# A change to a kernel

A Trainium2 kernel in raw Bass. Each change is traced through the code before it is run; then its result is given, and at the end why.

## The inputs

From the reference program:

~~~python
kernel_name = 'mk_rec_standalone_d1_rec_r8_16b425'
_drawn_inputs = setup_inputs
def setup_inputs(seed: int=0):
    np.random.seed(seed)
    _w = jnp.asarray
    def _rec_inputs():
        import jax
        import jax.numpy as jnp
        _rk = jax.random.key(seed)
        r_input = jax.random.randint(jax.random.fold_in(_rk, 1), (512, 200), 78, 199964, jnp.int32)
        return r_input
    r_input = _rec_inputs()
    def _L0_rec_setup():
        import jax, jax.numpy as jnp
        import numpy as np
        NTOKEN = 25000
        NINP = 64
        def gcn_conv(x, W, b, row, col, num_nodes):
            h = x @ W
            loop = jnp.arange(num_nodes, dtype=row.dtype)
            row_sl = jnp.concatenate([row, loop])
            col_sl = jnp.concatenate([col, loop])
            deg = jax.ops.segment_sum(jnp.ones_like(col_sl, dtype=h.dtype), col_sl, num_segments=num_nodes)
            dinv = jax.lax.rsqrt(jnp.maximum(deg, 1.0))
            norm = dinv[row_sl] * dinv[col_sl]
            msg = h[row_sl] * norm[:, None]
            out = jax.ops.segment_sum(msg, col_sl, num_segments=num_nodes)
            return out + b
        key = jax.random.key(seed)
        k1, k2, k3, k4, k5, k6, k7 = jax.random.split(key, 7)
        B, L, E = (64, 200, 250000)
        inp = jax.random.randint(k1, (B, L), 0, NTOKEN, dtype=jnp.int64 if jax.config.jax_enable_x64 else jnp.int32)
        input_timestamp = jax.random.randint(k2, (B, L), 0, 37500)
        input_id = jax.random.randint(k3, (B,), 0, NTOKEN)
        edge_index = jax.random.randint(k4, (2, E), 0, NTOKEN)
        emb = jax.random.normal(k5, (NTOKEN, NINP), dtype=jnp.float32) * np.sqrt(2.0 / (NTOKEN + NINP))
        emb = emb.at[0].set(0.0)
        W1 = jax.random.normal(k6, (NINP, 2 * NINP), dtype=jnp.float32) * np.sqrt(2.0 / (3 * NINP))
        b1 = jnp.zeros((2 * NINP,), dtype=jnp.float32)
        W2 = jax.random.normal(k7, (2 * NINP, NINP), dtype=jnp.float32) * np.sqrt(2.0 / (3 * NINP))
        b2 = jnp.zeros((NINP,), dtype=jnp.float32)
        return {'input': inp, 'input_timestamp': input_timestamp, 'input_id': input_id, 'edge_index': edge_index, 'emb': emb, 'W1': W1, 'b1': b1, 'W2': W2, 'b2': b2}
    _L0_rec_all = _L0_rec_setup()
    _L0_rec_in = {k: v for k, v in _L0_rec_all.items() if k in ('input_timestamp', 'input_id', 'edge_index', 'emb', 'W1', 'b1', 'W2', 'b2')}
    del _L0_rec_all
    return {'r_input': r_input, 'L0_rec_input_timestamp': _L0_rec_in['input_timestamp'], 'L0_rec_input_id': _L0_rec_in['input_id'], 'L0_rec_edge_index': _L0_rec_in['edge_index'], 'L0_rec_emb': _L0_rec_in['emb'], 'L0_rec_W1': _L0_rec_in['W1'], 'L0_rec_b1': _L0_rec_in['b1'], 'L0_rec_W2': _L0_rec_in['W2'], 'L0_rec_b2': _L0_rec_in['b2']}
def setup_inputs(seed=0):
    import zlib
    import numpy as np
    out = dict(_drawn_inputs(seed))
    spreads = {'L0_rec_b1': (0.0, 0.1), 'L0_rec_b2': (0.0, 0.1)}
    factors = {'L0_rec_emb': 8.0, 'L0_rec_W1': 8.0}
    for name, (base, spread) in spreads.items():
        noise = np.random.default_rng([zlib.crc32(name.encode()), seed]).standard_normal(out[name].shape)
        drawn = base * np.exp(spread * noise) if base else spread * noise
        out[name] = jnp.asarray(drawn.astype(out[name].dtype))
    for name, factor in factors.items():
        out[name] = (out[name] * factor).astype(out[name].dtype)
    return out
~~~

## The kernel

This version passes the check below. Parts that the changes do not touch are left out, as marked.

~~~python
from contextlib import ExitStack
import concourse.bass as bass
from concourse import mybir
F32 = mybir.dt.float32
BF16 = mybir.dt.bfloat16
F16 = mybir.dt.float16
I32 = mybir.dt.int32
U8 = mybir.dt.uint8
U16 = mybir.dt.uint16
ALU = mybir.AluOpType
ACT = mybir.ActivationFunctionType
AX = mybir.AxisListType
P = 128
NODES, FEAT, HID, EDGES = 25000, 64, 128, 250000
LOOKUPS = 512 * 200
NT = -(-NODES // P)
BT = 2
NB = NT // BT
BN = BT * P
ET = 4
EN = ET * P
VP = 4
RW = 512
EP = 125
EC = EDGES // EP
W8 = 8
SORTED = (24, 32, 32, 32, 40, 40, 50)
CHUNKS = len(SORTED)
SORT0 = [sum(SORTED[:c]) for c in range(CHUNKS)]
BATCHED = sum(SORTED)
TILES = [-(-n * W8 * EP // P) for n in SORTED]
GBS = [-(-t // W8) for t in TILES]
GB0 = [sum(GBS[:c]) for c in range(CHUNKS)]
GATHERS = sum(GBS)
VBS = [-(-(t + NB - 1) // W8) for t in TILES]
VB0 = [sum(VBS[:c]) for c in range(CHUNKS)]
BATCHES = sum(VBS)
GT = max(TILES)
WIDTH = [n * W8 for n in VBS]
CV = max(WIDTH)
LAG = (W8 - 1 + NB - 1) // W8
RINGB = 16
RINGT = RINGB * W8
RECIPROCAL = (1 << 18) // RINGT + 1
SLOTS = NB * W8
RANKS = SLOTS // 2
CODE = 4096
HALF = CODE // 2
NIBBLE = 16
SPLIT = 112
OUT_TILES = LOOKUPS // P
OUT_GROUP = 20
OUT_GROUPS = OUT_TILES // OUT_GROUP
OUT_SLOTS = 8
GROUPS = NT // ET
HALF8 = W8 // 2
CREDIT = 2
VISIT_CREDIT = 2 * W8 // 4
ADD_CREDIT = 2 * W8
TRING = 8
RING = 2 * W8
LATE_ADDS = (4, 5, 6, 7)
BEHIND = W8 + len(LATE_ADDS)
FIRST_ALONE = 6
VISITS_AFTER = (0, 4, 8, 10, 8, 8, 12)
ALONE = sum(SORTED[1:]) - FIRST_ALONE + sum(VISITS_AFTER)
UNIT = 4
UNITS = -(-NB // UNIT)
SPAN = 8
FEW = SPAN - 1
SCALED = 14
ON_ACT = (2, 5, 7)
ON_DVE = W8 - len(ON_ACT)
LOW = 2 * P
HIGH = NT // 2
HROW = LOW + 1 + W8
HBUF = 4
HISTW = HBUF * W8 * (HROW + 1) // 2
BY_SIGN = 3
BY_ONEHOT = W8 - BY_SIGN
SHARE = 4
SIGNS = SPAN * BY_SIGN - 1
NOWHERE = 600.0
MARK = 1 << 16
assert NT % ET == 0 and CV <= RW and BATCHED * W8 == EC and GROUPS % 2 and NB == HIGH and BN == LOW and NT % SCALED == 0
assert all(n % SPAN == 0 for n in SORTED[:-1]) and all(n % 2 == 0 for n in SORTED + VISITS_AFTER) and FIRST_ALONE % 2 == 0
assert ALONE <= VB0[CHUNKS - 1] and ALONE + GROUPS <= BATCHES and NB // 2 % 2 and UNITS * SPAN <= SORT0[CHUNKS - 1]
assert OUT_GROUPS * OUT_GROUP == OUT_TILES and OUT_SLOTS * OUT_GROUP <= NT and TRING == W8 and SHARE == HALF8
assert P * NT // NIBBLE + 1 <= HALF and NIBBLE * LOW == CODE and RANKS <= 512 and W8 % SHARE == 0 and HBUF * HIGH <= 2 * NT
assert all(t * RECIPROCAL >> 18 == t // RINGT for t in range(GATHERS * W8)) and GATHERS * W8 * RECIPROCAL < 1 << 23
assert HISTW <= RINGT * FEAT and RINGT <= P and GATHERS * P < 1 << 15
assert CV * P < MARK and MARK // P % RW == 0 and CV <= P * VP and SLOTS + (VP + 4) * NB <= 4 * CV
def dve_rank(k):
    return k - sum(m < k for m in ON_ACT)
def chunk_of(n):
    return max(c for c in range(CHUNKS) if GB0[c] <= n)
def real_tiles(n):
    c = chunk_of(n)
    return min(W8, TILES[c] - (n - GB0[c]) * W8)
def span_parts(c):
    first, end = SORT0[c] // SPAN, (SORT0[c] + SORTED[c]) // SPAN
    cuts = [first] + [x for x in (UNITS - 1, UNITS) if first < x < end] + [end]
    return list(zip(cuts, cuts[1:]))
def unit_block(u):
    return min(u * (UNIT // BT), NB // 2 - UNIT // BT)
def build(nc, r_input, edge_index, embT, W1T, b1, W2, b2, out):
    with ExitStack() as ctx:
        def sb(name, shape, dt):
            return ctx.enter_context(nc.sbuf_tensor(name, shape, dt))
        def sem(name):
            return ctx.enter_context(nc.semaphore(name))
        table = [nc.dram_tensor(f"table{r}", [P * NT, FEAT], F32).ap() for r in range(2)]
        lookup = nc.dram_tensor("lookup", [P * NT + P, FEAT], F32).ap()
        visits_dram = nc.dram_tensor("visits_dram", [2, CHUNKS, P * VP], I32).ap()
        counts_dram = nc.dram_tensor("counts_dram", [CHUNKS, SLOTS], U16).ap()
        acc = sb("acc", [P, NT, FEAT], F32)
        RINGW = RINGT * FEAT
        scratch = sb("scratch", [P, RINGW + 3 * EC], I32)
        rows, cols = (acc[:, a:a + 32, :].bitcast(I32).rearrange("p t f -> p (t f)")[:, 0:EC] for a in (32, 64))
        row_base = acc[:, 96:128, :].bitcast(I32).rearrange("p t f -> p (t f)")[:, 0:EC]
        low_byte, high_byte = (cols.bitcast(U8).rearrange("p (e b) -> p e b", b=4)[:, :, b] for b in range(2))
        digit_i = [scratch[:, RINGW + k * EC:RINGW + (k + 1) * EC] for k in range(2)]
        digit = [d.bitcast(F32) for d in digit_i]
        edge_hi = scratch[:, RINGW + 2 * EC:RINGW + 3 * EC].bitcast(F16)
        ramp = sb("ramp", [P, RW], F16)
        order = sb("order", [P, BN], F16)
        zeros = sb("zeros", [P, 512], F16)
        ones = sb("ones", [P, P], F16)
        before = sb("before", [P, P], BF16)
        after = sb("after", [P, P], BF16)
        itself = sb("itself", [P, P], BF16)
        hi_onehot = sb("hi_onehot", [P, 2, W8, NT], F16)
        lo_rows = scratch[:, 0:HISTW].bitcast(F16).rearrange("p (b j n) -> p b j n", b=HBUF, j=W8)
        hi_rows = hi_onehot[:, :, :, :].rearrange("p b j n -> p (b j n)")[:, 0:HBUF * W8 * HIGH].rearrange("p (b j n) -> p b j n", b=HBUF, j=W8)
        lo_onehot = sb("lo_onehot", [P, 2, W8, P], F16)
        late = sb("late", [P, TRING * CV + 2 * W8 * P + 2 * RING * BN], F16)
        edge_lo = late[:, 0:2 * EC]
        lo_half = late[:, 2 * EC:4 * EC].bitcast(F32)
        emb_sb = late[:, 4 * EC:4 * EC + 4 * UNIT * P // BT].bitcast(F32)
        b1_sb = sb("b1_sb", [HID, 1], F32)
        b2_rep = sb("b2_rep", [P, FEAT], F32)
        w12 = sb("w12", [P, 2 * FEAT], F32)
        c_rep = sb("c_rep", [P, FEAT], F32)
        deg = sb("deg", [P, NT], F32)
        dinv = sb("dinv", [P, NT], F32)
        dtmp = sb("dtmp", [P, NT], F32)
        seed = sb("seed", [P, CHUNKS, SLOTS], U16)
        dec_all = sb("dec", [P, 4 * CV], F32)
        dec = [dec_all[:, k * CV:(k + 1) * CV] for k in range(2)]
        dec_i = [dec_all[:, k * CV:(k + 1) * CV].bitcast(I32) for k in range(2, 4)]
        running = dec_all[:, 0:SLOTS]
        ended = dec_all[:, SLOTS:SLOTS + VP * NB].rearrange("p (k n) -> p k n", k=VP)
        tot, endt = (dec_all[:, SLOTS + (VP + k) * NB:SLOTS + (VP + k + 1) * NB] for k in range(2))
        tot_i, low = (dec_all[:, SLOTS + (VP + k) * NB:SLOTS + (VP + k + 1) * NB].bitcast(I32) for k in range(2, 4))
        visit_no_i = sb("visit_no_i", [P, VP], I32)
        visit_no = sb("visit_no", [P, VP], F32)
        blk_f = sb("blk_f", [P, VP], F32)
        tile_of = sb("tile_of", [P, CHUNKS, VP], F32)
        tile_of_ring = sb("tile_of_ring", [P, VP], F32)
        tile_i = sb("tile_i", [P, VP], I32)
        visit_at = sb("visit_at", [P, 2, CHUNKS * VP], I32)
        ends_batch = sb("ends_batch", [P, 1], F32)
        ends = sb("ends", [P, NB], I32)
        visits = sb("visits", [2, BATCHES * W8], I32)
        blk_onehot = sb("blk_onehot", [P, W8, NB], BF16)
        place_i = sb("place_i", [P, 2, W8], I32)
        prt16 = sb("prt16", [P, W8, 2], F16)
        tcol = sb("tcol", [P, 2, W8], I32)
        prt_onehot = sb("prt_onehot", [P, 2, W8, P], F16)
        at = [0, TRING * CV, TRING * CV + 2 * W8 * P, TRING * CV + 2 * W8 * P + 2 * RING * BN]
        tcol_onehot = late[:, at[0]:at[1]].rearrange("p (r t) -> p r t", r=TRING)
        piece = late[:, at[1]:at[2]].rearrange("p (k j m) -> p k j m", k=2, j=W8)
        source = sb("source", [P, GATHERS * W8], I32)
        target = sb("target", [P, BATCHES * W8], F32)
        w1_sb, w2_sb, b1_rep = (lo_onehot[:, 0, :, :].rearrange("p j m -> p (j m)").bitcast(F32)[:, a:b]
                                for a, b in ((0, 2 * FEAT), (2 * FEAT, 3 * FEAT), (3 * FEAT, 3 * FEAT + P)))
        visit_source = lo_onehot[:, 0, :, :].rearrange("p j m -> p (j m)")[:, 0:2 * CV].bitcast(F32)
        turned = lo_onehot[:, 1, :, :].rearrange("p j m -> p (j m)").bitcast(F32)
        visit_tile = hi_onehot[:, :, :, :].rearrange("p b j n -> p (b j n)")[:, 0:2 * VP * GT].bitcast(F32).rearrange(
            "p (k t) -> p k t", k=VP)
        identity = sb("identity", [P, P], F32)
        target_onehot = late[:, at[2]:at[3]].bitcast(F32).rearrange("p (r n) -> p r n", r=RING)
        distance = sb("distance", [P, 2 * LOW], F16)
        by_group = distance[0:HIGH, :].bitcast(F32)
        sign_half = sb("sign_half", [HIGH, LOW + 1], F32)[:, :]
        summed = sb("summed", [HIGH, 2, CHUNKS, W8], F32)
        counted = sb("counted", [HIGH, CHUNKS, W8], U16)
        zero_col = sb("zero_col", [P, 1], F32)
        one_col = sb("one_col", [P, 1], F32)
        gath = scratch[:, 0:RINGW].bitcast(F32).rearrange("p (k f) -> p k f", k=RINGT)
        ramp_i = target[:, 0:RW].bitcast(I32)
        order_i = target[:, RW:RW + BN].bitcast(I32)
        ask_i = scratch[:, RINGW:RINGW + OUT_TILES]
        spare_row = sb("spare_row", [P, 1], F32)
        ask_f = late[:, 2 * OUT_TILES:4 * OUT_TILES].bitcast(F32)
        out_rows = acc[:, 0:OUT_SLOTS * OUT_GROUP, :].rearrange("p (h k) f -> p h k f", h=OUT_SLOTS)
        ps = ctx.enter_context(nc.psum_tensor("ps", [P, 8, 512], F32))
        rank_ps = ps[:, 0:2, 0:RANKS]
        place_ps = [[ps[:, 2 + k, 0:w] for k in range(2)] for w in WIDTH]
        visit_ps = [ps[:, 4 + k // SHARE, k % SHARE * BT * FEAT:(k % SHARE + 1) * BT * FEAT] for k in range(RING)]
        deg_ps = ps[:, 6, 0:NT]
        onehot_ps, sign_ps = (ps[0:HIGH, k, 0:HROW] for k in (6, 7))
        emb_ps = ps[:, 4, :]
        w_ps = ps[:, 4, :]
        tiles_ps = ps[:, 2, 0:GT]
        turned_ps = ps[0:CV // VP, 3, :]
        cols_loaded = sem("cols_loaded")
        rows_loaded = sem("rows_loaded")
        weights_loaded = sem("weights_loaded")
        ask_loaded = sem("ask_loaded")
        emb_loaded = sem("emb_loaded")
        ints_made = sem("ints_made")
        triangles_made = sem("triangles_made")
        ramps_cast = sem("ramps_cast")
        b1_spread = sem("b1_spread")
        w12_done = sem("w12_done")
        w12_copied = sem("w12_copied")
        emb_multiplied = sem("emb_multiplied")
        emb_copied = sem("emb_copied")
        table_scaled = sem("table_scaled")
        edge_step = sem("edge_step")
        edge_cast = sem("edge_cast")
        halves_made = sem("halves_made")
        hist_onehots = sem("hist_onehots")
        counters_set = sem("counters_set")
        sign_rows = sem("sign_rows")
        sign_copied = sem("sign_copied")
        group_step = sem("group_step")
        turned_degrees = sem("turned_degrees")
        counts_made = sem("counts_made")
        counts_stored = sem("counts_stored")
        counts_spread = sem("counts_spread")
        hist_added = sem("hist_added")
        chunk_counted = sem("chunk_counted")
        counts_copied = sem("counts_copied")
        deg_copied = sem("deg_copied")
        deg_step = sem("deg_step")
        constant_added = sem("constant_added")
        root_taken = sem("root_taken")
        base_step = sem("base_step")
        mark_step = sem("mark_step")
        identity_made = sem("identity_made")
        visits_stored = sem("visits_stored")
        visits_loaded = sem("visits_loaded")
        visit_tiles = sem("visit_tiles")
        turned_made = sem("turned_made")
        turned_copied = sem("turned_copied")
        tiles_made = sem("tiles_made")
        sources_ready = sem("sources_ready")
        rank_zeroed = sem("rank_zeroed")
        rank_seeded = sem("rank_seeded")
        blk_onehots = sem("blk_onehots")
        rank_summed = sem("rank_summed")
        rank_advanced = sem("rank_advanced")
        rank_step = sem("rank_step")
        pieces_ready = sem("pieces_ready")
        tcol_onehots = sem("tcol_onehots")
        columns_placed = sem("columns_placed")
        decode_step = sem("decode_step")
        target_onehots = sem("target_onehots")
        act_onehots = sem("act_onehots")
        distances = sem("distances")
        gathered = [[sem(f"gathered_{which}_{r}") for which in ("even", "odd")] for r in range(2)]
        landed_of = [sem(f"landed_of_{r}") for r in range(2)]
        waits_passed = sem("waits_passed")
# ... lines 266 to 275 left out
        RANK = 6
        DEC = 7
        table_v = [t.rearrange("(g p h) f -> p g h f", p=P, h=BT) for t in table]
        lookup_v = lookup[0:P * NT, :].rearrange("(g p h) f -> p g h f", p=P, h=BT)
        ROUND_TILES = [[sum(real_tiles(m) for m in range(b, n + 1, 2)) for n in range(b, GATHERS, 2)] for b in range(2)]
        def landed(r, n):
            return gathered[r][n % 2], 16 * ROUND_TILES[n % 2][n // 2]
        block = ctx.enter_context(nc.Block())
        @block.sync
        def _(sp):
# ... lines 286 to 295 left out
            def spread_counts(a, b):
                sp.dma_start(counts_dram[a:b, :].rearrange("c (n j) -> n c j", j=W8), counted[:, a:b, :]).then_inc(counts_stored, 16)
                sp.wait_ge(counts_stored, 16 if a == 0 else 2 * 16)
                sp.dma_start(seed[:, a:b, :], counts_dram[a:b, :].rearrange("(a c) k -> a c k", a=1).broadcast_to(
                    [P, b - a, SLOTS])).then_inc(counts_spread, 16)
            for u in range(UNITS):
                if u > 0:
                    sp.wait_ge(emb_multiplied, u)
                for h in range(2):
                    first = (unit_block(u) + h * (NB // 2)) * BN
                    sp.dma_start(emb_sb[h * FEAT:(h + 1) * FEAT, :], embT[:, first:first + UNIT * P]).then_inc(emb_loaded, 16)
                if u == COUNTS_SPAN:
                    sp.wait_ge(counts_made, 1)
                    spread_counts(0, 1)
# ... lines 310 to 321 left out
            def count_landings(r):
                for n in range(GATHERS):
                    sp.wait_ge(*landed(r, n))
                    sp.sem_inc(landed_of[r], P)
# ... lines 326 to 361 left out
                def gather(place, t, batch):
                    pool.indirect_dma_start(
                        out=place, out_offset=None, in_=table[r],
                        in_offset=bass.IndirectOffsetOnAxis(ap=source[:, t:t + 1], axis=0)).then_inc(batch, 16)
# ... lines 366 to 394 left out
        def _(act):
# ... lines 396 to 414 left out
            def sign_batch(s, b, first=BY_ONEHOT):
                act.wait_ge(hist_added, s + 1)
                for j in range(first, W8):
                    act.activation(lo_rows[0:EP, b, j, 0:LOW + 1], ramp[0:EP, 0:LOW + 1], ACT.Sign,
                                   bias=lo_half[0:EP, bass.ds(s * W8 + j, 1)], scale=-1.0).then_inc(sign_rows, 1)
            def sign_span(i):
                for k in range(SPAN):
                    sign_batch(i * SPAN + k, k % HBUF, first=BY_ONEHOT + (k == FEW))
            def copy_unit(u, n):
                act.wait_ge(emb_multiplied, u + 1)
                act.copy(acc[:, :, :].rearrange("p (s t) f -> p s t f", s=2)[:, :, bass.ds(n, UNIT), :],
                         emb_ps.rearrange("p (q s f) -> p s q f", s=2, f=FEAT)).then_inc(emb_copied, 1)
            def copy_counts(c):
                act.wait_ge(hist_added, SORT0[c] + SORTED[c] + HBUF)
                act.copy(summed[:, 0, c, :], onehot_ps[:, LOW + 1:HROW]).then_inc(counts_copied, 1)
                act.copy(summed[:, 1, c, :], sign_ps[:, LOW + 1:HROW]).then_inc(counts_copied, 1)
            for c in range(CHUNKS):
                for a, b in span_parts(c):
# ... lines 433 to 436 left out
                    if a == UNITS - 1:
                        copy_unit(a, unit_block(a) * BT)
                for s in range((SORT0[c] + SORTED[c]) // SPAN * SPAN, SORT0[c] + SORTED[c]):
                    sign_batch(s, s % HBUF)
                copy_counts(c)
            act.activation(sign_half, sign_ps[:, 0:LOW + 1], ACT.Copy, scale=0.5).then_inc(sign_copied, 1)
            def scale_column(s, j, b):
                if j % HALF8 == 0:
                    act.wait_ge(columns_placed, s * 2 + (j // HALF8 + 1))
                for k in range(2):
                    made = act.activation(piece[0:EP, k, j, :], prt_onehot[0:EP, b, j, :], ACT.Copy,
                                          scale=digit[k][0:EP, bass.ds(s * W8 + j, 1)])
                made.then_inc(pieces_ready, 1)
            def act_onehot(g, k, odd):
                n = g * len(ON_ACT) + ON_ACT.index(k)
                act.wait_ge(act_onehots, n + 1)
                act.activation(distance[:, 0:BN], order[:, :], ACT.Abs, bias=target[:, bass.ds(g * W8 + k, 1)], scale=-1.0).then_inc(distances, 1)
                act.wait_ge(distances, n + 1)
                act.wait_ge(visits_multiplied, g * 2 + (k // SHARE + 1 + VISIT_CREDIT - RING // SHARE))
                act.activation(target_onehot[:, odd * W8 + k, :], distance[:, 0:BN], ACT.Relu, bias=one_col[:, 0:1],
                               scale=-1.0).then_inc(act_onehots, 1)
            def columns(s, b, between=None, odd=0):
                for j in range(W8):
                    if j % (W8 // 2) == 0:
                        act.wait_ge(rank_step, s * RANK + (RANK - 1 + j // (W8 // 2)))
                    scale_column(s, j, b)
                    if between is not None and j in (2, 5):
                        act_onehot(between, ON_ACT[1 + j // 5], odd)
            def visit_batch(g, odd):
                for k in ON_ACT:
                    act_onehot(g, k, odd)
            def both(s, b, g, odd):
                act_onehot(g, ON_ACT[0], odd)
                columns(s, b, between=g, odd=odd)
# ... lines 471 to 474 left out
            columns(1, 1)
            for i in range(1, SORTED[0] // 2):
                for b in range(2):
                    columns(i * 2 + b, b)
            g = 0
            for c in range(1, CHUNKS):
                s, end = SORT0[c], SORT0[c] + SORTED[c]
                if c == 1:
                    for i in range(0, FIRST_ALONE // 2):
                        for b in range(2):
                            columns(s + i * 2 + b, b)
                    s += FIRST_ALONE
                    act.wait_ge(decode_step, DEC)
                for i in range(0, (end - s) // 2):
# ... lines 489 to 492 left out
                for a in range(2):
                    act.dma_start(visits_dram[a, c].rearrange("(p k) -> p k", p=P),
                                  visit_at[:, a, c * VP:(c + 1) * VP]).then_inc(visits_stored, 16)
                for k in range(VISITS_AFTER[c]):
                    visit_batch(g + k, k % 2)
                    if k == 0:
                        act.wait_ge(visits_stored, 2 * 16 * (c + 1))
                        act.dma_start(visits[:, VB0[c] * W8:(VB0[c] + VBS[c]) * W8], visits_dram[:, c, 0:VBS[c] * W8]).then_inc(visits_loaded, 16)
                g += VISITS_AFTER[c]
                act.wait_ge(decode_step, (c + 1) * DEC)
            end, ended_at = act.alloc_register("end"), act.alloc_register("ended_at")
            def scale_block(r, n, by, step):
                act.load([ended_at], ends[0:1, bass.ds(n, 1)])
                act.reg_alu(end, ended_at, CODE - 1, ALU.bitwise_and)
                if r == 1:
                    act.reg_alu(end, end, BATCHES * W8, ALU.add)
                act.wait_ge(visits_added, end)
                act.wait_ge(constant_added, n * BT + (r * NT + BT))
                for k in range(BT):
                    tile = acc[:, bass.ds(n * BT + k, 1), :].rearrange("p a f -> p (a f)")
                    act.activation(tile, tile, ACT.Copy, scale=by[:, bass.ds(n * BT + k, 1)]).then_inc(step, 1)
            def store_pair(table, n, step, written):
                act.wait_ge(step, n * ET + ET)
                act.dma_start(table[:, bass.ds(n * (ET // BT), ET // BT), :, :],
                              acc[:, bass.ds(n * ET, ET), :].rearrange("p (g h) f -> p g h f", h=BT)).then_inc(written, 16)
# ... lines 518 to 530 left out
        def _(pe):
            def clear(bank_ap):
                return pe.matmul(bank_ap, zeros[:, 0:P], zeros[:, 0:bank_ap.shape[1]], start=True, stop=False,
                                 skip_group_check=True)
            def add(dst, lhsT, rhs):
                return pe.matmul(dst, lhsT, rhs, start=False, stop=False, skip_group_check=True)
# ... lines 537 to 550 left out
            def count_batch(s, b, signs, first=BY_ONEHOT):
                pe.wait_ge(hist_onehots, s * 2 + 2)
                for j in range(W8):
                    if j == first:
                        pe.wait_ge(sign_rows, signs)
                    last = add(onehot_ps if j < first else sign_ps, hi_rows[0:EP, b, j, :],
                               lo_rows[0:EP, b, j, 0:HROW])
                last.then_inc(hist_added, 1)
            def multiply_unit(u):
                pe.wait_ge(emb_loaded, u * 32 + 32)
                pe.wait_ge(emb_copied, u + 1)
                nodes = emb_sb.rearrange("f (g p h) -> f g h p", p=P, h=BT)
                for q in range(UNIT):
                    last = pe.matmul(emb_ps[:, q * 2 * FEAT:(q + 1) * 2 * FEAT], nodes[:, q // BT, q % BT, :], w12[:, :],
                                     start=True, stop=True)
                last.then_inc(emb_multiplied, 1)
            def count_span(i, with_unit):
                for k in range(SPAN):
                    count_batch(i * SPAN + k, k % HBUF, i * SIGNS + min((k + 1) * BY_SIGN, SIGNS), first=BY_ONEHOT + (k == FEW))
                    if with_unit and k == SPAN // 2 - 1:
                        multiply_unit(i)
            for c in range(CHUNKS):
                if c > 0:
                    pe.wait_ge(counts_copied, 2 * c)
                for a, b in span_parts(c):
                    for i in range(a, b):
                        count_span(i, a < UNITS)
                spans = (SORT0[c] + SORTED[c]) // SPAN
                for s in range(spans * SPAN, SORT0[c] + SORTED[c]):
                    count_batch(s, s % HBUF, spans * SIGNS + (s - spans * SPAN + 1) * BY_SIGN)
            pe.wait_ge(group_step, 2)
            for h in range(2):
# ... lines 583 to 586 left out
            def rank_before(s):
                pe.wait_ge(blk_onehots, s + 1)
                for h in range(2):
                    last = add(rank_ps[:, h, :], before[0:EP, :], halves[0:EP, h, :])
                last.then_inc(rank_summed, 1)
            def rank_rest(s):
                pe.wait_ge(rank_step, s * RANK + 1)
                for counted_by in (after, itself):
                    for h in range(2):
                        last = add(rank_ps[:, h, :], counted_by[0:EP, :], halves[0:EP, h, :])
                last.then_inc(rank_advanced, 1)
            def place_column(s, j, c):
                pe.wait_ge(pieces_ready, s * W8 + (j + 1 + PIECE_CREDIT))
                pe.wait_ge(tcol_onehots, s * W8 + (j + 1))
                for k in range(2):
                    last = add(place_ps[c][k], piece[0:EP, k, j, :], tcol_onehot[0:EP, j % TRING, 0:WIDTH[c]])
                if j % HALF8 == HALF8 - 1:
                    last.then_inc(columns_placed, 1)
            place_of = [pe.alloc_register(f"place_of_{k}") for k in range(W8)]
            needed = pe.alloc_register("needed")
            def load_places(r, g):
                pe.load(place_of, visits[1:2, bass.ds((g - r * BATCHES) * W8, W8)])
                pe.reg_alu(needed, place_of[W8 - 1], (1 << 15) - P, ALU.bitwise_and)
                pe.reg_alu(place_of[W8 - 1], place_of[W8 - 1], P - 1, ALU.bitwise_and)
            def wait_landed(r):
                pe.wait_ge(landed_of[r], needed)
# ... lines 613 to 628 left out
            def plain_batch(r, g, odd, alone=False):
                load_places(r, g)
                wait_landed(r)
                for k in range(W8):
                    multiply_visit(r, g, k, odd, alone)
            def turn_sources(c):
                pe.wait_ge(decode_step, c * DEC + DEC)
                pe.wait_ge(sources_ready, c + 1)
                for k in range(VP):
                    last = pe.matmul(turned_ps[0:WIDTH[c] // VP, k * P:(k + 1) * P],
                                     visit_source.rearrange("p (i k) -> p k i", k=VP)[:, k, 0:WIDTH[c] // VP],
                                     identity[:, :], start=True, stop=True)
                last.then_inc(turned_made, 1)
            def pick_tiles(c):
                pe.wait_ge(turned_copied, c + 1)
                pe.wait_ge(visit_tiles, c * VP + VP)
                for k in range(VP):
                    last = pe.matmul(tiles_ps[:, 0:TILES[c]], turned[0:WIDTH[c] // VP, k * P:(k + 1) * P], visit_tile[0:WIDTH[c] // VP, k, 0:TILES[c]],
                                     start=(k == 0), stop=(k == VP - 1))
                last.then_inc(tiles_made, 1)
            def open_chunk(c):
                if c > 0:
                    pe.wait_ge(sources_ready, c + 1)
                for k in range(2):
                    clear(place_ps[c][k])
# ... lines 654 to 657 left out
            def place_batch(s, c):
                rank_before(s + 1)
                for j in range(W8):
                    place_column(s, j, c)
                    if j == 1:
                        rank_rest(s + 1)
            def both(s, c, g, odd, more=True):
                load_places(0, g)
                if more:
                    rank_before(s + 1)
                wait_landed(0)
                for k in range(W8):
                    multiply_visit(0, g, k, odd)
                    place_column(s, k, c)
                    if more and k == 2:
                        rank_rest(s + 1)
            for i in range(0, SORTED[0] // 2 - 1):
                for b in range(2):
                    place_batch(i * 2 + b, 0)
            place_batch(SORTED[0] - 2, 0)
            pe.wait_ge(rank_seeded, 4)
            place_batch(SORTED[0] - 1, 0)
            pe.wait_ge(identity_made, 1)
            turn_sources(0)
            pick_tiles(0)
            g = 0
            for c in range(1, CHUNKS):
                s, end = SORT0[c], SORT0[c] + SORTED[c]
                open_chunk(c)
                if c == 1:
                    for i in range(0, FIRST_ALONE // 2):
                        for b in range(2):
                            place_batch(s + i * 2 + b, c)
                    s += FIRST_ALONE
                    pe.wait_ge(visits_loaded, 16)
                more = c + 1 < CHUNKS
# ... lines 694 to 701 left out
                turn_sources(c)
                for k in range(VISITS_AFTER[c]):
                    plain_batch(0, g + k, k % 2)
                    if k == 0:
                        pick_tiles(c)
                g += VISITS_AFTER[c]
                pe.wait_ge(visits_loaded, 16 * (c + 1))
            def visits_alone(r, first, count):
                for i in range(0, count // 2):
                    for b in range(2):
                        plain_batch(r, i * 2 + (first + b), (first + b) % 2, alone=True)
                if count % 2:
                    plain_batch(r, first + count - 1, (first + count - 1) % 2, alone=True)
# ... lines 715 to 717 left out
        def _(dve):
# ... lines 719 to 724 left out
            def chain(step, first=0):
                n = [first]
                def link(ins):
                    n[0] += 1
                    ins.then_inc(step, 1)
                    dve.wait_ge(step, n[0])
                return link
            E = slice(0, EP)
# ... lines 733 to 740 left out
            def rows_equal(place, width, of_row, digits):
                pairs = [EP, digits.shape[1], width // 2, 2]
                return dve.tensor_tensor(place.rearrange("p j (w r) -> p j w r", r=2),
                                         of_row.rearrange("p (w r) -> p w r", r=2).unsqueeze(1).broadcast_to(pairs),
                                         digits.unsqueeze(2).broadcast_to(pairs), ALU.is_equal)
# ... lines 746 to 754 left out
            def digit_rows(s, b, first=BY_ONEHOT):
                dve.wait_ge(hist_added, s + 1)
                rows_equal(lo_rows[E, b, 0:first, 0:LOW], LOW, ramp[E, 0:LOW],
                           edge_lo[E, bass.ds(s * (2 * W8), 2 * first)].rearrange("p (j r) -> p j r", r=2)).then_inc(hist_onehots, 1)
                rows_equal(hi_rows[E, b, :, :], HIGH, ramp[E, 0:HIGH],
                           edge_hi[E, bass.ds(s * (2 * W8), 2 * W8)].rearrange("p (j r) -> p j r", r=2)).then_inc(hist_onehots, 1)
            def digit_spans(a, b):
                for i in range(a, b):
                    for k in range(SPAN):
                        digit_rows(i * SPAN + k, k % HBUF, first=BY_ONEHOT + (k == FEW))
            def base_numbers(c, part):
                n = [c * BASE_STEPS + BASE_AT[part]]
                if part > 0:
                    dve.wait_ge(base_step, n[0])
                def step(ins):
                    n[0] += 1
                    ins.then_inc(base_step, 1)
                    if n[0] < c * BASE_STEPS + BASE_AT[part + 1]:
                        dve.wait_ge(base_step, n[0])
# ... lines 774 to 821 left out
            def seed_ranks(c):
                dve.wait_ge(base_step, (c + 1) * BASE_STEPS)
                dve.wait_ge(rank_advanced, SORT0[c] + 1)
                for h in range(2):
                    half = slice(h * W8 // 2, (h + 1) * W8 // 2)
                    dve.tensor_scalar(rank_ps[:, h, :].rearrange("p (j n) -> p j n", n=NB),
                                      seed[:, c, :].rearrange("p (n j) -> p j n", j=W8)[:, half, :],
                                      -1.0, None, ALU.add).then_inc(rank_seeded, 1)
# ... lines 830 to 832 left out
            marked(dve.tensor_scalar(ends_batch[:, :], tile_i[:, 0:1], float(W8 - 1), float(P), ALU.is_equal, ALU.mult))
            digit_spans(0, COUNTS_SPAN)
            dve.wait_ge(counts_copied, 2)
            dve.tensor_tensor(counted[:, 0, :], summed[:, 0, 0, :], summed[:, 1, 0, :], ALU.add).then_inc(counts_made, 1)
            digit_spans(COUNTS_SPAN, BASE_SPAN)
            for k in range(BASE_PARTS):
                base_numbers(0, k)
            dve.wait_ge(rank_zeroed, 1)
            seed_ranks(0)
            digit_spans(BASE_SPAN, BATCHED // SPAN)
            for s in range(BATCHED // SPAN * SPAN, BATCHED):
                digit_rows(s, s % HBUF)
            step = chain(group_step)
# ... lines 846 to 853 left out
            def degrees():
                dve.wait_ge(turned_degrees, 1)
                root(dve.tensor_scalar(deg[:, :].rearrange("p (g h) -> p g h", h=2), deg_ps.rearrange("p (h g) -> p g h", h=2),
                                       1.0, 1.0, ALU.add, ALU.max))
            def roots():
                dve.wait_ge(root_taken, 1)
                root(dve.reciprocal(dinv[:, :], dtmp[:, :]))
                root(dve.tensor_tensor(dtmp[:, :], dinv[:, :], dinv[:, :], ALU.mult))
                root(dve.tensor_tensor(dtmp[:, :], dtmp[:, :], deg[:, :], ALU.mult))
                root(dve.tensor_scalar(dtmp[:, :], dtmp[:, :], -0.5, 1.5, ALU.mult, ALU.add))
                root(dve.tensor_tensor(dinv[:, :], dinv[:, :], dtmp[:, :], ALU.mult))
            def root_products():
                root(dve.tensor_tensor(dtmp[:, :], dinv[:, :], dinv[:, :], ALU.mult))
                root(dve.tensor_tensor(deg[:, :], deg[:, :], dinv[:, :], ALU.mult))
            def scale_table(k):
                tiles = slice(k * SCALED, (k + 1) * SCALED)
                if k == 0:
                    dve.wait_ge(emb_copied, UNITS + 1)
                dve.tensor_tensor(acc[:, tiles, :], acc[:, tiles, :], dinv[:, tiles].unsqueeze(2).broadcast_to([P, SCALED, FEAT]),
                                  ALU.mult).then_inc(table_scaled, 1)
            def constant_tiles(r, row, n, done):
                dve.wait_ge(visits_added, done)
                for k in range(ET):
                    tile = acc[:, bass.ds(n * ET + k, 1), :].rearrange("p a f -> p (a f)")
                    dve.scalar_tensor_tensor(tile, row[:, :], deg[:, bass.ds(n * ET + k, 1)], tile, ALU.mult,
                                             ALU.add).then_inc(constant_added, 1)
                dve.wait_ge(constant_added, n * ET + (r * NT + ET))
            def find_asked():
                step = chain(ask_step)
                dve.wait_ge(ask_loaded, 16)
                step(dve.tensor_scalar(ask_f, ask_i[:, :], 0.0, float(NODES), ALU.is_lt, ALU.mult))
                step(dve.tensor_tensor(ask_f, ask_f, ask_i[:, :], ALU.add))
                step(dve.tensor_scalar(ask_i[:, :], ask_f, 0.0, float(NODES - 1), ALU.max, ALU.min))
                step(dve.tensor_scalar(spare_row[:, :], visit_no[:, 0:1], 1.0 / VP, float(P * NT - (NODES - 1)), ALU.mult, ALU.add))
                step(dve.tensor_scalar(ask_f, ask_f, float(NODES), spare_row[:, 0:1], ALU.is_ge, ALU.mult))
                step(dve.tensor_tensor(ask_i[:, :], ask_i[:, :], ask_f, ALU.add))
            block_of = [dve.alloc_register(f"block_of_{k}") for k in range(W8)]
            def block_onehots(s):
                dve.wait_ge(rank_advanced, s + 1)
                rows_equal(blk_onehot[E, :, :], NB, ramp[E, 0:NB],
                           edge_hi[E, bass.ds(s * (2 * W8), 2 * W8)].rearrange("p (j r) -> p j r", r=2)).then_inc(blk_onehots, 1)
            def least_ranks(s):
                dve.wait_ge(rank_summed, s + 1)
                with nc.allow_low_precision(reason="a whole number"):
                    dve.tensor_reduce(place_i[E, 0, :].rearrange("p (h j) -> p h j", h=2),
                                      rank_ps[E, :, :].rearrange("p h (j n) -> p h j n", n=NB), AX.X,
                                      ALU.min).then_inc(rank_step, 1)
            def cut_places(s, b):
                dve.wait_ge(rank_step, s * RANK + 1)
                dve.tensor_scalar(place_i[E, 1, :], place_i[E, 0, :], P - 1, None, ALU.bitwise_and).then_inc(rank_step, 1)
                dve.tensor_scalar(tcol[E, b, :], place_i[E, 0, :], 7, RW - 1, ALU.logical_shift_right,
                                  ALU.bitwise_and).then_inc(rank_step, 1)
            def cast_places(s):
                dve.wait_ge(rank_step, s * RANK + 2)
                dve.tensor_copy(prt16[E, :, :], place_i[E, 1, :].unsqueeze(2).broadcast_to([EP, W8, 2])).then_inc(rank_step, 1)
            def partition_onehots(s, b, h):
                half = slice(h * W8 // 2, (h + 1) * W8 // 2)
                if h == 0:
                    dve.wait_ge(rank_step, s * RANK + 4)
                    dve.wait_ge(pieces_ready, s * W8 + (PIECE_CREDIT - W8))
                rows_equal(prt_onehot[E, b, half, :], P, ramp[E, 0:P], prt16[E, half, :]).then_inc(rank_step, 1)
            def column_onehot(s, j, b, c):
                if j % HALF8 == 0:
                    dve.wait_ge(columns_placed, s * 2 + (j // HALF8 + 1))
                dve.tensor_scalar(tcol_onehot[E, j % TRING, 0:WIDTH[c]], ramp[E, 0:WIDTH[c]], tcol[E, b, j:j + 1], None,
                                  ALU.is_equal).then_inc(tcol_onehots, 1)
            def load_blocks(r, g):
                dve.load(block_of, visits[0:1, bass.ds((g - r * BATCHES) * W8, W8)])
            def target_onehot_of(r, g, k, odd, alone=False):
                if not alone and k in ON_ACT:
                    return
                dve.wait_ge(visits_multiplied, g * 2 + (k // SHARE + 1 + VISIT_CREDIT - RING // SHARE))
                dve.tensor_scalar(target_onehot[:, odd * W8 + k, :], order[:, :], target[:, bass.ds((g - r * BATCHES) * W8 + k, 1)], None,
                                  ALU.is_equal).then_inc(target_onehots, 1)
            def add_visit(g, k, odd):
                if k % SHARE == 0:
                    dve.wait_ge(visits_multiplied, g * 2 + (k // SHARE + 1 + VISIT_CREDIT))
                dve.wait_ge(visits_added, g * W8 + (k + ADD_CREDIT))
                blk = dve.snap(block_of[k], min_val=0, max_val=NB - 1)
                dst = acc[:, bass.ds(blk * BT, BT), :]
                dve.tensor_tensor(dst, dst, visit_ps[odd * W8 + k].rearrange("p (n f) -> p n f", f=FEAT),
                                  ALU.add).then_inc(visits_added, 1)
            def visit_batch(r, g, odd, late=True, add=True, alone=True):
                for k in range(W8):
                    target_onehot_of(r, g, k, odd, alone)
                    if k < len(LATE_ADDS):
                        if late:
                            add_visit(g - 2, LATE_ADDS[k], odd)
                    elif add:
                        if k == len(LATE_ADDS):
                            load_blocks(r, g - 1)
                        add_visit(g - 1, k - len(LATE_ADDS), 1 - odd)
            def last_adds(r, g, odd):
                for k in LATE_ADDS:
                    add_visit(g - 1, k, 1 - odd)
                load_blocks(r, g)
                for k in range(W8):
                    add_visit(g, k, odd)
            def decode(c):
                dve.wait_ge(columns_placed, (SORT0[c] + SORTED[c]) * 2 + CREDIT)
                n = [0]
                def link(ins):
                    n[0] += 1
                    ins.then_inc(decode_step, 1)
                    if n[0] < DEC:
                        dve.wait_ge(decode_step, c * DEC + n[0])
                w = WIDTH[c]
                link(dve.tensor_scalar(dec_i[0][:, 0:w], place_ps[c][1], float(HALF), None, ALU.add))
                link(dve.tensor_scalar(dec_i[1][:, 0:w], dec_i[0][:, 0:w], 8, None, ALU.logical_shift_right))
                link(dve.tensor_scalar(dec_i[0][:, 0:w], dec_i[0][:, 0:w], LOW - 1, None, ALU.bitwise_and))
                link(dve.scalar_tensor_tensor(dec[1][:, 0:w], place_ps[c][0], float(NIBBLE), dec_i[1][:, 0:w], ALU.mult, ALU.add))
                link(dve.tensor_scalar(visit_source[:, 0:w], dec[1][:, 0:w], -float(NIBBLE), 0.0, ALU.add, ALU.max))
                link(dve.tensor_scalar(dec[0][:, 0:w], place_ps[c][0], 0.0, NOWHERE, ALU.is_equal, ALU.mult))
                link(dve.tensor_tensor(target[:, VB0[c] * W8:(VB0[c] + VBS[c]) * W8], dec[0][:, 0:w], dec_i[0][:, 0:w], ALU.add))
            def spread_tiles(c):
                for k in range(VP):
                    dve.tensor_scalar(visit_tile[0:WIDTH[c] // VP, k, 0:TILES[c]], ramp[0:WIDTH[c] // VP, 0:TILES[c]], tile_of_flat[0:WIDTH[c] // VP, c * VP + k:c * VP + k + 1],
                                      None, ALU.is_equal).then_inc(visit_tiles, 1)
            def copy_turned(c):
                dve.wait_ge(turned_made, c + 1)
                dve.tensor_copy(turned[0:WIDTH[c] // VP, :], turned_ps[0:WIDTH[c] // VP, :]).then_inc(turned_copied, 1)
            def copy_tiles(c):
                dve.wait_ge(tiles_made, c + 1)
                dve.tensor_copy(source[:, GB0[c] * W8:GB0[c] * W8 + TILES[c]], tiles_ps[:, 0:TILES[c]]).then_inc(sources_ready, 1)
            tile_of_flat = tile_of[:, :, :].rearrange("p c k -> p (c k)")
            dve.wait_ge(edge_step, EDGE_STEPS)
            def first_places(s):
                block_onehots(s)
                least_ranks(s)
                cut_places(s, 0)
                cast_places(s)
                for h in range(2):
                    partition_onehots(s, 0, h)
            first_places(0)
            degrees()
            def sort_batch(s, b, c):
                block_onehots(s + 1)
                column_onehot(s, 0, b, c)
                column_onehot(s, 1, b, c)
                least_ranks(s + 1)
                column_onehot(s, 2, b, c)
                cut_places(s + 1, 1 - b)
                column_onehot(s, 3, b, c)
                cast_places(s + 1)
                partition_onehots(s + 1, 1 - b, 0)
                column_onehot(s, 4, b, c)
                partition_onehots(s + 1, 1 - b, 1)
                for j in range(5, W8):
                    column_onehot(s, j, b, c)
            for s in range(SORTED[0]):
                if s == SORTED[0] - 1:
                    seed_ranks(1)
                sort_batch(s, s % 2, 0)
                if s == 1:
                    roots()
                elif 1 < s < 2 + NT // SCALED:
                    scale_table(s - 2)
                if 0 <= s - BASE_FROM < BASE_PARTS:
                    base_numbers(1, s - BASE_FROM)
            decode(0)
            spread_tiles(0)
            copy_turned(0)
            root_products()
            copy_tiles(0)
            def both(s, c, b, g, odd, late=True, add=True, last=False):
                if not last:
                    block_onehots(s + 1)
                target_onehot_of(0, g, 0, odd)
                column_onehot(s, 0, b, c)
                if late:
                    add_visit(g - 2, 4, odd)
                target_onehot_of(0, g, 1, odd)
                if late:
                    add_visit(g - 2, 5, odd)
                column_onehot(s, 1, b, c)
                target_onehot_of(0, g, 3, odd)
                if not last:
                    least_ranks(s + 1)
                if late:
                    add_visit(g - 2, 6, odd)
                column_onehot(s, 2, b, c)
                if not last:
                    cut_places(s + 1, 1 - b)
                if late:
                    add_visit(g - 2, 7, odd)
                column_onehot(s, 3, b, c)
                if add:
                    load_blocks(0, g - 1)
                target_onehot_of(0, g, 4, odd)
                if add:
                    add_visit(g - 1, 0, 1 - odd)
                if not last:
                    cast_places(s + 1)
                column_onehot(s, 4, b, c)
                target_onehot_of(0, g, 6, odd)
                if add:
                    add_visit(g - 1, 1, 1 - odd)
                if not last:
                    partition_onehots(s + 1, 1 - b, 0)
                column_onehot(s, 5, b, c)
                if not last:
                    partition_onehots(s + 1, 1 - b, 1)
                if add:
                    add_visit(g - 1, 2, 1 - odd)
                column_onehot(s, 6, b, c)
                if add:
                    add_visit(g - 1, 3, 1 - odd)
                column_onehot(s, 7, b, c)
            g = 0
            for c in range(1, CHUNKS):
                s, end = SORT0[c], SORT0[c] + SORTED[c]
                more = c + 1 < CHUNKS
                if c == 1:
                    for i in range(0, FIRST_ALONE // 2):
                        for b in range(2):
                            sort_batch(s + i * 2 + b, b, c)
                    s += FIRST_ALONE
                    dve.wait_ge(visits_loaded, 16)
                    for b in range(2):
                        both(s + b, c, b, g + b, b, late=False, add=b > 0)
                    s, g = s + 2, g + 2
                parts = BASE_PARTS if more else 0
                half = (end - s - 2 - parts) // 4 * 2
                if half > 0:
                    for i in range(0, half // 2):
                        for b in range(2):
                            both(s + i * 2 + b, c, b, g + i * 2 + b, b)
                for k in range(parts):
                    both(s + half + k, c, k % 2, g + half + k, k % 2)
                    base_numbers(c + 1, k)
                if end - s - 2 > half + parts:
                    for i in range(0, (end - s - 2 - parts - half) // 2):
                        for b in range(2):
                            both(s + half + parts + i * 2 + b, c, b, g + half + parts + i * 2 + b, b)
                g += end - s
                both(end - 2, c, 0, g - 2, 0)
                if more:
                    seed_ranks(c + 1)
                both(end - 1, c, 1, g - 1, 1, last=not more)
                decode(c)
                spread_tiles(c)
                copy_turned(c)
                for k in range(VISITS_AFTER[c]):
                    visit_batch(0, g + k, k % 2, alone=False)
                    if k == 0:
                        copy_tiles(c)
                g += VISITS_AFTER[c]
                dve.wait_ge(visits_loaded, 16 * (c + 1))
            dve.wait_ge(decode_step, CHUNKS * DEC)
            def constant_batches(r, row, g):
                first = g * W8 + (W8 - BEHIND + ADD_CREDIT)
                for i in range(0, GROUPS // 2):
                    for b in range(2):
                        visit_batch(r, i * 2 + (g + b), (g + b) % 2)
                        constant_tiles(r, row, i * 2 + b, i * (2 * W8) + (first + b * W8))
                visit_batch(r, g + GROUPS - 1, (g + GROUPS - 1) % 2)
                constant_tiles(r, row, GROUPS - 1, first + (GROUPS - 1) * W8)
            def plain_batches(r, g, count):
                for i in range(0, count // 2):
                    for b in range(2):
                        visit_batch(r, i * 2 + (g + b), (g + b) % 2)
                if count % 2:
                    visit_batch(r, g + count - 1, (g + count - 1) % 2)
            constant_batches(0, c_rep, ALONE)
            plain_batches(0, ALONE + GROUPS, BATCHES - ALONE - GROUPS)
            last_adds(0, BATCHES - 1, (BATCHES - 1) % 2)
            dve.wait_ge(visits_added, BATCHES * W8 + ADD_CREDIT)
            find_asked()
            dve.wait_ge(second_written, 16 * GROUPS)
            for b in range(2):
                visit_batch(1, BATCHES + b, (BATCHES + b) % 2, late=False, add=b > 0)
            constant_batches(1, b2_rep, BATCHES + 2)
            plain_batches(1, BATCHES + 2 + GROUPS, BATCHES - 2 - GROUPS)
            last_adds(1, 2 * BATCHES - 1, (2 * BATCHES - 1) % 2)
            dve.wait_ge(visits_added, 2 * BATCHES * W8 + ADD_CREDIT)
PIECE_CREDIT = 2 * W8
BASE_AT = (0, 1, 6, 9, 10, 12, 14, 15, 17, 22, 25)
BASE_STEPS = BASE_AT[-1]
BASE_PARTS = len(BASE_AT) - 1
BASE_FROM = SORTED[0] - 1 - BASE_PARTS
COUNTS_SPAN = 3
BASE_SPAN = 8
ASK_STEPS = 6
EDGE_STEPS = 4
def kernel(**inputs):
    import numpy as np
    import concourse.bacc as bacc
    from concourse.bass_utils import run_bass_kernel_spmd
    emb = np.asarray(inputs["L0_rec_emb"])
    embT = np.zeros((FEAT, NT * P), emb.dtype)
    embT[:, 0:NODES] = emb.T
    arrays = {
        "r_input": np.ascontiguousarray(np.asarray(inputs["r_input"]).reshape(-1)),
        "edge_index": np.ascontiguousarray(inputs["L0_rec_edge_index"]),
        "embT": embT,
        "W1T": np.ascontiguousarray(np.asarray(inputs["L0_rec_W1"]).T),
        "b1": np.ascontiguousarray(inputs["L0_rec_b1"]),
        "W2": np.ascontiguousarray(inputs["L0_rec_W2"]),
        "b2": np.ascontiguousarray(inputs["L0_rec_b2"]),
    }
    nc = bacc.Bacc("TRN2", target_bir_lowering=False, num_devices=1)
    args = [nc.dram_tensor(name, a.shape, mybir.dt.from_np(a.dtype), kind="ExternalInput").ap() for name, a in arrays.items()]
    args.append(nc.dram_tensor("out", [LOOKUPS, FEAT], F32, kind="ExternalOutput").ap())
    build(nc, *args)
    r = run_bass_kernel_spmd(nc, [arrays], core_ids=[0])
    return r.results[0]["out"].reshape(512, 200, FEAT)
~~~

## The check

Each version is built for the chip and then run in the instruction-level simulator with its race detector on. The run must end, and the outputs must be finite and agree with the reference within bounds. A version can fail by a data race, a semaphore race, a deadlock, NaN or inf, wrong values, a read of memory that it has not written, or a refusal by the build. The simulator fills memory that was never written with NaN and refuses most reads of bytes that still belong to an earlier tile. The race detector takes semaphore waits and drains, with what follows from them, as order. Queue order serves between TensorE's matmuls and transposes, except in the row-tile case below; on another engine it does not order a compute instruction's write after an earlier compute instruction's read, whatever the distance. It also counts as data races, when nothing orders them, two engines on one PSUM bank and 32-partition quadrant, reads included; two matmuls from different row tiles of one tiling mode into one bank and quadrant; and two Pool instructions in which different Q7 cores both read or both write the same 16 partitions, the cores being counted from each operand's start partition. A wait on an engine's compute instruction covers its earlier compute instructions. Most reads of SBUF or PSUM bytes last written under another tensor's name are refused, padding included.

## Change 1, to the kernel above

~~~diff
--- before.py
+++ after.py
@@ -24,7 +24,7 @@
 EP = 125
 EC = EDGES // EP
 W8 = 8
-SORTED = (24, 32, 32, 32, 40, 40, 50)
+SORTED = (32, 40, 40, 40, 40, 32, 26)
 CHUNKS = len(SORTED)
 SORT0 = [sum(SORTED[:c]) for c in range(CHUNKS)]
 BATCHED = sum(SORTED)
@@ -61,8 +61,8 @@
 RING = 2 * W8
 LATE_ADDS = (4, 5, 6, 7)
 BEHIND = W8 + len(LATE_ADDS)
-FIRST_ALONE = 6
-VISITS_AFTER = (0, 4, 8, 10, 8, 8, 12)
+FIRST_ALONE = 8
+VISITS_AFTER = (0, 12, 12, 12, 14, 16, 8)
 ALONE = sum(SORTED[1:]) - FIRST_ALONE + sum(VISITS_AFTER)
 UNIT = 4
 UNITS = -(-NB // UNIT)
~~~

### Trace

1. What the diff alters.
   - Hunk one: `SORTED` becomes (32, 40, 40, 40, 40, 32, 26). It moves `SORT0`, `TILES`, `GBS`, `VBS`, `WIDTH`, `CV`, `GT`, the widths in PSUM banks 2 and 3, the sizes of `late`, `dec`, `source`, `target` and `visits`, and the counts awaited on `hist_added` and `counts_copied`.
   - Hunk two: `FIRST_ALONE` becomes 8 and `VISITS_AFTER` becomes (0, 12, 12, 12, 14, 16, 8). It moves `ALONE` and the batch numbers `g` on ACT, PE and DVE.

2. Do the asserts hold?
   - `SORTED` sums to 250, and its first six entries divide by 8.
   - `TILES` = 250, 313 ×4, 250, 204. `GBS` = 32, 40 ×4, 32, 26, so `GATHERS` = 250 and 250·128 = 32000 < 32768.
   - `VBS` = 44, 52 ×4, 44, 38, so `BATCHES` = 334 and `VB0` = 0, 44, 96, 148, 200, 252, 296.
   - `CV` = 416, and 784 + 8·98 = 1568 ≤ 1664.
   - `ALONE` = 218 − 8 + 74 = 284 ≤ 296, and 284 + 49 = 333 ≤ 334. `UNITS * SPAN` = 200 ≤ 224.
   - The reciprocal holds to 2000 tiles, since 2000/2^18 = 0.00763 is below 1/128.

   No assert refuses the build.

3. Do the aliased views fit?
   - `late` has 3328 + 2048 + 8192 = 13568 elements. `emb_sb` ends at 9024, and `ask_f` ends at 3200, inside `tcol_onehot`'s 3328.
   - `visit_source` takes 832 of 1024, and `visit_tile` takes 2504 of 3136.
   - `turned_ps` has 104 partitions, and the widths use 88, 104 and 76.

   Space closes.

4. Does the histogram phase still agree with its fixed constants? `COUNTS_SPAN = 3` is unchanged. DVE runs `digit_spans(0, COUNTS_SPAN)`, batches 0 to 23, then `dve.wait_ge(counts_copied, 2)`. The old first chunk had 24 batches, exactly three spans. The new one has 32, which is four spans.

5. Who raises `counts_copied`? Only ACT's `copy_counts`, after `act.wait_ge(hist_added, SORT0[c] + SORTED[c] + HBUF)`. For c = 0 that was 28 and is now 32 + 4 = 36. The `HBUF` of 4 is a starting credit: `digit_rows` waits `hist_added >= s + 1` before batch 0, and buffers rotate over four. The lines that set it are left out, but both printed waits agree on it.

6. Can `hist_added` reach 36?
   - PE's `count_batch` adds one per batch after `pe.wait_ge(hist_onehots, s * 2 + 2)`.
   - DVE's first 24 batches raise `hist_onehots` to 48. Batch 23 needs 48 and passes, leaving `hist_added` at 4 + 24 = 28.
   - Batch 24 needs 50. The next two increments come from `digit_rows(24, 0)`, in `digit_spans(COUNTS_SPAN, BASE_SPAN)`, after the wait on `counts_copied`.

   DVE therefore holds the onehots that PE needs.

7. Could ACT get past by another route? `span_parts(0)` now gives (0, 4), so ACT continues into span 3. `sign_batch(24)` to `sign_batch(27)` pass at `hist_added` 25 to 28. `sign_batch(28)` needs 29 and stops. `copy_counts(0)` lies after that, so `counts_copied` stays 0. The cycle is DVE on ACT, ACT on PE, PE on DVE. SP also stops at `u == COUNTS_SPAN` on `counts_made`, which DVE would raise after its wait. No printed line raises any of these semaphores elsewhere.

8. Do the visit numbers of the second hunk stay behind the loaded visits?
   - c = 1: 32 + 12 gives g = 44, equal to `VB0[1]`.
   - c = 2 and c = 3 give 96 and 148, equal to `VB0[2]` and `VB0[3]`.
   - c = 4: 148 + 40 + 14 = 202, while `VB0[4]` = 200.
   - c = 5 gives 250 ≤ 252, and c = 6 gives 284 ≤ 296.

   At k = 12 of chunk 4, PE's `load_places(0, 200)` reads `visits[1:2, 1600:1608]`, which ACT's DMA of chunk 4 writes. The wait `pe.wait_ge(visits_loaded, 16 * (c + 1))` comes only after that loop. DVE's `load_blocks(0, 200)` stands the same way. The Trainium skill's DMA page gives the completion semaphore as the order for landed data, so the printed lines leave this read unordered. It is a second fault, reached much later.

9. Do the other loop counts hold? For c = 1, `half` is (30 − 12)//4·2 = 8, then 10 parts, then 10 more. For c = 2, it is 14, 10 and 14. For c = 6, it is 12 and 12. `BASE_FROM` = 21 puts the base parts at s = 21 to 30, and `scale_table` runs at s = 2 to 15. The parities stay even, so these close. The bodies of `base_numbers` and `multiply_visit` are partly left out and are not needed.

10. Ranking. The unordered read of `visits` lies in chunk 4, behind the histogram phase. The histogram phase cannot finish on any schedule: after 24 batches DVE waits for counts that need 32. The forecast is a deadlock, met before any sorted chunk begins.

Verdict before the run: it deadlocks (chance of passing: 2 in 100).

### Result

The version deadlocked.

~~~text
DeadlockException: Deadlock detected!
simulate(): machine quiescent with 64 timeline(s) still parked — deadlock:
  core 0 I-104981: parked on SemWait { wait: SyncWait { sync_type: semaphore, id: 128, ant_name: Some("counts_copied"), wait_mode: sem_ge_imm, wait_value: Some(2), wait_reg: None }, receive_overhead_ns: 7 }
  core 0 I-1292: parked on SemWait { wait: SyncWait { sync_type: semaphore, id: 166, ant_name: Some("first_written"), wait_mode: sem_ge_imm, wait_value: Some(224), wait_reg: None }, receive_overhead_ns: 8 }
  core 0 I-17593: parked on SemWait { wait: SyncWait { sync_type: semaphore, id: 126, ant_name: Some("hist_added"), wait_mode: sem_ge_imm, wait_value: Some(29), wait_reg: None }, receive_overhead_ns: 8 }
[cut]
~~~

## Trying a fix

Steps 4 to 7 found it: `counts_copied` 2 is DVE's wait, `hist_added` 29 ACT's in `sign_batch(28)`; `first_written` 224 is likely downstream. The message is cut. `COUNTS_SPAN` must follow `SORTED[0]`; step 8's overrun needs two visits moved from chunk 4 to 5.

~~~diff
--- before.py
+++ after.py
@@ -63,5 +63,5 @@
 BEHIND = W8 + len(LATE_ADDS)
 FIRST_ALONE = 8
-VISITS_AFTER = (0, 12, 12, 12, 14, 16, 8)
+VISITS_AFTER = (0, 12, 12, 12, 12, 18, 8)
 ALONE = sum(SORTED[1:]) - FIRST_ALONE + sum(VISITS_AFTER)
 UNIT = 4
@@ -1132,5 +1132,5 @@
 BASE_PARTS = len(BASE_AT) - 1
 BASE_FROM = SORTED[0] - 1 - BASE_PARTS
-COUNTS_SPAN = 3
+COUNTS_SPAN = SORTED[0] // SPAN
 BASE_SPAN = 8
 ASK_STEPS = 6
~~~

With `COUNTS_SPAN` 4, DVE supplies all 32 batches, so `hist_added` reaches 36 and ACT copies the counts. SP's stop moves to unit 4, already loaded by then. The visit numbers end at 44, 96, 148, 200, 250 and 284, never beyond `VB0`, and `ALONE` stays 284. The risk is a left-out line that relies on the old chunk sizes, or the even `BATCHES` of 334; a pass is likelier. Chance of passing: 77 in 100.

The patched version passed the check.

The run confirms both edits together; neither was tested alone, and the patched version was not run on a chip. The patch cures both faults and adds no ordering. The cause's "two visits" are two batches of eight visits each. The forecast's "already loaded by then" is wrong: SP has issued unit 4's DMAs before it stops, but awaits no landing.

## Why change 1 failed

A producer must issue its whole share of what a count needs before it waits for a result of that count. The rule is the code's own waits: ACT copies the first chunk only after all of its batches. In the kernel before the change, 24 // 8 equalled the fixed 3.

Visits may be read only after their load is awaited. Before the change, `g` ended at 30, 70, 112, 160, 208 and 270 after chunks 1 to 6, below `VB0` at 36, 80, 124, 168, 220 and 272.

A chip would hang too (not run): the Trainium skill's page on debugging hangs lists unsatisfiable semaphore waits as a cause.

The trace in hindsight. Steps 4 to 7 decided it. Recounted, one clause is false: step 1 lets hunk one move the counts awaited on `counts_copied`, but the printed waits there, 2 on DVE and `2 * c` on PE, do not depend on `SORTED`. No later step rests on it. The starting credit of 4, set in a left-out line, is settled by the parked wait for 29 after 24 batches.

The second fault in step 8 stands in the code: 188 + 14 = 202 passes `VB0[4]` = 200 before `visits_loaded` is awaited for chunk 4. It was never run by itself, as the deadlock comes first. The patched version does not have it: 12 batches there end at 200, and chunk 5 with 18 ends at 250, below 252.

To carry over. When a chunk size changes, recheck every fixed span constant that places a wait for that chunk's results: the producer must issue its whole part of the chunk before it waits on a count raised only when the chunk is complete.
